# A change to a kernel

A Trainium2 kernel in raw Bass. Each change is traced through the code before it is run; then its result is given, and at the end why.

## The inputs

From the reference program:

~~~python
kernel_name = 'mk_vit_tower_d2_tok_img1024_r4_19e65e'
~~~

The reference program's inputs, by name, type and shape:

~~~text
x: float32 [16, 256, 256, 1]
L0_tok_Wa: float32 [1024, 1]
L0_tok_ba: float32 [1]
L0_tok_Wd1: float32 [3072, 3]
L0_tok_bd1: float32 [3]
L0_tok_Wd2: float32 [12288, 3]
L0_tok_bd2: float32 [3]
L0_tok_Wd3: float32 [49152, 3]
L0_tok_bd3: float32 [3]
L0_attn_W_attn: float32 [768, 256]
L0_attn_b_attn: float32 [768]
L0_attn_W_proj: float32 [256, 256]
L0_attn_b_proj: float32 [256]
L0_ffn_ln_gamma: float32 [256]
L0_ffn_ln_beta: float32 [256]
L0_ffn_fc1_q: int32 [256, 1024]
L0_ffn_fc1_scales: float32 [2, 1024]
L0_ffn_fc1_bias: float32 [1024]
L0_ffn_fc2_q: int32 [1024, 256]
L0_ffn_fc2_scales: float32 [8, 256]
L0_ffn_fc2_bias: float32 [256]
L1_attn_Wqkv: float32 [3072, 256]
L1_attn_bqkv: float32 [3072]
L1_attn_Wout: float32 [256, 1024]
L1_attn_bout: float32 [256]
L1_attn_rel_k_emb: float32 [129, 64]
L1_attn_rel_v_emb: float32 [129, 64]
L1_attn_alphas_raw: float32 [3, 16]
L1_ffn_gate_w: float32 [32, 256]
L1_ffn_gate_b: float32 [32]
L1_ffn_w1: float32 [32, 257, 1024]
L1_ffn_w2: float32 [32, 1025, 256]
~~~

## The kernel

This version passes the check below. Parts that the changes do not touch are left out, as marked.

~~~python
from contextlib import ExitStack
import concourse.bass as bass
from concourse import mybir
ALU = mybir.AluOpType
ACT = mybir.ActivationFunctionType
AX = mybir.AxisListType
F32 = mybir.dt.float32
BF16 = mybir.dt.bfloat16
I32 = mybir.dt.int32
P = 128
B = 16
T = 256
C = 256
NT = T // P
NC = C // P
EPS = 1e-5
NEG = -1e30
IMGS = 4
GROUPS = B // IMGS
RB = 32
BR = T // RB
LEVELS = 3
H0, D0, SLOT = 16, 16, 32
HPM = P // SLOT
MQ = H0 // HPM
F0 = 1024
NF = F0 // P
H1, D1 = 16, 64
INNER = H1 * D1
MAXREL = 64
TOPK = T // 4
ROUNDS = TOPK // 8
EXTW = 3 * P - 1
NREL = 2 * MAXREL + 1
PITCH = 3 * P
BAND = 2 * MAXREL - 1
ORDER = 3
E1, HID, K1 = 32, 1024, 8
NH = HID // P
WBUFS = 4
class Chain:
    def __init__(self, eng, sem):
        self.eng, self.sem, self.n = eng, sem, 0
    def step(self, ins):
        self.n += 1
        ins.then_inc(self.sem, 1)
        return self.n
    def link(self, ins):
        self.step(ins)
        self.eng.wait_ge(self.sem, self.n)
    def after(self, n):
        self.eng.wait_ge(self.sem, n)
def build(nc, A, out, stop="", dbg=None):
    with ExitStack() as ctx:
        def sb(name, shape, dt=F32):
            return ctx.enter_context(nc.sbuf_tensor(name, shape, dt))
        def sem(name):
            return ctx.enter_context(nc.semaphore(name))
        def dram(name, shape):
            return nc.dram_tensor(name, shape, F32, kind="Internal").ap()
        bank = [ctx.enter_context(nc.psum_tensor(f"bank{i}", [P, 512], F32)) for i in range(8)]
# ... lines 62 to 111 left out
        def bcast(ap, n=P):
            return ap.partition_broadcast(n)
# ... lines 114 to 139 left out
        with ExitStack() as stage:
            def ssb(name, shape, dt=F32):
                return stage.enter_context(nc.sbuf_tensor(name, shape, dt))
# ... lines 143 to 187 left out
                def load(g):
                    sp.dma_start(img[:, g % 2, :, :], A["x"][IMGS * g:IMGS * (g + 1)].rearrange(
                        "i (r k) c -> (i r) k c", k=BR)).then_inc(s_img[g % 2], 16)
# ... lines 191 to 237 left out
            def _(pe):
                pe.wait_ge(s_const, 16)
                for g in range(GROUPS):
                    pe.wait_ge(s_dots, g + 1)
                    pe.matmul(bank[0][:, 0:10], block_ones[:, :], dots[:, :], start=True,
                              stop=True).then_inc(s_sums, 1)
            @block.scalar
            def _(act):
                for g in range(GROUPS):
                    act.wait_ge(s_logit, g + 1)
                    act.activation(expo[:, :], logit[:, :], ACT.Exp).then_inc(s_exp, 1)
                act.wait_ge(s_load, 16 * len(loads))
                flat = alphas[:, :, :].rearrange("p k h -> p (k h)")
                act.activation(flat, flat, ACT.Exp, scale=-1.0).then_inc(s_exp, 1)
# ... lines 252 to 350 left out
        def bsem(name):
            body[name] = sem(name)
            return body[name]
# ... lines 354 to 368 left out
        pT0_ps = bsem("probsT0_in_psum")
        pT0_ready = bsem("probsT0_ready")
        o0_ps = bsem("heads0_in_psum")
# ... lines 372 to 402 left out
        av_ready = bsem("av_ready")
        mix_ready = bsem("orders_mixed")
        mT_ps = bsem("mixedT_in_psum")
        mT_ready = bsem("mixedT_ready")
        load_end = bsem("tail_tokens_loaded")
        r1_ps = bsem("projected1_in_psum")
        end_done = bsem("attention1_done")
        end_saved = bsem("attention1_saved")
        stats_end = bsem("tail_stats_ready")
        rstd_end_ready = bsem("tail_rstd_ready")
        xn_end_ready = bsem("tail_xn_ready")
        xnT_end_ps = bsem("tail_xnT_in_psum")
        xnT_end_ready = bsem("tail_xnT_ready")
        lg_ps = bsem("gate_logits_in_psum")
        gmax_ready = bsem("gate_max_ready")
        gexp_ready = bsem("gate_exp_ready")
        g_ready = bsem("gates_ready")
        gT_ps = bsem("gatesT_in_psum")
        gT_ready = bsem("gatesT_ready")
        mg_ps = bsem("merged_in_psum")
        mg_kept = bsem("merged_kept")
        body_sems = sorted(s.num for s in body.values())
        assert body_sems == list(range(body_sems[0], body_sems[0] + len(body_sems)))
        arrived = sem("engines_at_turn_end")
        go = {n: sem(f"next_turn_{n}") for n in ("pool", "act", "dve", "pe")}
        merged = sb("merged", [P, NC, E1, B])
        def turn_end(eng, name):
            eng.drain().then_inc(arrived, 1)
            eng.wait_ge(go[name], 1)
            eng.sem_clear(go[name])
        def all_turns(eng, turn):
            turn(0, None, None)
            turn(1, 0, None)
            with eng.Fori(1, B - 1) as b:
                turn(b + 1, b, b - 1)
            turn(None, B - 1, B - 2)
            turn(None, None, B - 1)
        class Counts:
            def __init__(self, nxt, now, old):
                self.f0, self.f1 = (1 if now is not None else H1), (H1 if nxt is not None else H1 - 1)
                self.pair0 = 1 if now is not None else H1 // 2
                self.g0, self.g1 = (-1 if old is not None else 0), (H1 - 2 if now is not None else -1)
            def fronts(self, h):
                return [h + 1] if self.f0 <= h + 1 <= self.f1 else []
            def rels_early(self, h):
                return [f for f in self.fronts(h) if f == self.f0]
            def rels_ahead(self, h):
                return [h + 2] if self.f0 < h + 2 <= self.f1 else []
            def makes_pair(self, h):
                return h % 2 == 0 and 2 * self.pair0 <= h + 2 <= self.f1
            def backs(self, h):
                return [h - 1] if self.g0 <= h - 1 <= self.g1 else []
            def f(self, f):
                return f - self.f0 + 1
            def g(self, g):
                return g - self.g0 + 1
            def f_like(self, f):
                return (f - self.f0) // 2 + 1
            def g_like(self, g):
                return (g - self.g0) // 2 + 1
        NORM0, TURN0, QK0, V0, V0_TAKE = 0, 2, 4, 8, 10
        PROJ1, ADD1, NORM_END, TURN_END, LOGITS = 12, 15, 16, 17, 18
        GMAX, GATES, GT, MERGE, MCOPY = 20, 22, 23, 24, 26
        HEADS0 = 9
        TURN_Y, PROJ0, ADD0 = 39, 40, 42
        NORM1, NORM2, TURN2, UP, DOWN, ADDF = 43, 44, 45, 46, 50, 54
        NORM3, TURN3, V1 = 55, 56, 57
        BANKS0 = (3, 7)
        BANKS_V = (0, 6, 3, 7)
        FH = NF // 2
        def step0(p):
            k = (p - HEADS0) * 2 // 3
            return k if p >= HEADS0 and HEADS0 + (3 * k + 1) // 2 == p else -99
        MIX_AT = {1: 3, 5: 0, 9: 1, 13: 2}
        TURN_AT = {2: 3, 7: 0, 11: 1, 15: 2}
        GROUP = H1 // 4
        with ExitStack() as stage:
            def ssb(name, shape, dt=F32):
                return stage.enter_context(nc.sbuf_tensor(name, shape, dt))
            big = ssb("big", [P, NF, T])
            qkT0, hid = big, big
            v1_next = big[:, :, :].rearrange("p (t a) n -> p t (a n)", t=NT)
            v0 = ssb("v0", [P, NT, C])
            nmax0 = ssb("nmax0", [P, 2, NT])
            sum0 = ssb("sum0", [P, NT, H0])
            rsum0 = ssb("rsum0", [P, NT, H0])
            probs0 = ssb("probs0", [P, 2, 3 * P])
            probsT0 = ssb("probsT0", [P, 2, 3 * P])
            y0 = ssb("y0", [P, NT, C])
            yT0 = ssb("yT0", [P, NC, T])
            qkT1 = ssb("qkT1", [P, 2, 2, T])
            v1 = ssb("v1", [P, NT, INNER])
            xnT1 = ssb("xnT1", [P, NC, T])
            rel_sb = ssb("rel_sb", [P, 2, NT, PITCH])
            rel_in = ssb("rel_in", [P, 2, NT, T])
            scores = ssb("scores", [P, 2, NT, T])
            work = ssb("work", [P, NT, T])
            top = ssb("top", [P, 2, NT, ROUNDS, 8])
            nmax1 = ssb("nmax1", [P, 2, NT])
            probs1 = ssb("probs1", [P, 2, NT, T])
            sum1 = ssb("sum1", [P, 2, NT])
            rsum1 = ssb("rsum1", [P, 2, NT])
            band = ssb("band", [P, 2, NT, P])
            bandT = ssb("bandT", [P, 2, NT, P])
            probsT1 = ssb("probsT1", [P, 2, NT, T])
            av = ssb("av", [P, ORDER, NT, INNER])
            mixT = ssb("mixT", [P, INNER // P, T])
            end = ssb("end", [P, NT, C])
            xn_end = ssb("xn_end", [P, NT, C])
            xnT_end = ssb("xnT_end", [P, NC, T])
            stats_e = ssb("stats_e", [P, NT, 6])
            meanvar_e = ssb("meanvar_e", [P, NT, 2])
            vareps_e = ssb("vareps_e", [P, NT])
            rstd_e = ssb("rstd_e", [P, NT])
            lg = ssb("lg", [E1, T])
            gsum = ssb("gsum", [E1, 4])
            top_g = ssb("top_g", [E1, 8])
            rest = ssb("rest", [E1, T])
            g_cur = ssb("g_cur", [E1, T])
            gT = ssb("gT", [P, NT, E1])
            block = stage.enter_context(nc.Block())
            @block.sync
            def _(sp):
                def turn(nxt, now, old):
                    n = Counts(nxt, now, old)
                    def rel_write(f):
                        sp.wait_ge(rel_ready, n.f(f))
                        if f - 2 >= n.f0:
                            sp.wait_ge(s1_ready, n.f(f - 2))
                        sp.dma_start(rel_scr[f % 2].rearrange("t p x -> p t x")[:, :, 0:EXTW],
                                     rel_sb[:, f % 2, :, 0:EXTW]).then_inc(rel_out[f % 2], 16)
                    def rel_read(f):
                        sp.wait_ge(rel_out[f % 2], 16 * n.f_like(f))
                        sp.dma_start(rel_in[:, f % 2, :, :], skewed(rel_scr, f % 2, P - 1, -1, T))\
                            .then_inc(rel_back[f % 2], 16)
                    def att_write(g):
                        if g >= 0:
                            sp.wait_ge(p1_ready, g + 1)
                        if g - 2 >= n.g0:
                            sp.wait_ge(att_back[g % 2], 16 * n.g_like(g - 2))
                            sp.wait_ge(wT_ps, n.g(g - 2))
                        sp.dma_start(att_scr[g % 2].rearrange("t p x -> p t x")[:, :, MAXREL:MAXREL + T],
                                     probs1[:, g % 2, :, :]).then_inc(att_out[g % 2], 16)
                    def att_read(g):
                        sp.wait_ge(att_out[g % 2], 16 * n.g_like(g))
                        sp.dma_start(band[:, g % 2, :, 0:BAND], skewed(att_scr, g % 2, 1, 1, BAND, P))\
                            .then_inc(att_back[g % 2], 16)
# ... lines 550 to 553 left out
                    for h in range(H1):
                        for g in n.backs(h):
                            att_write(g)
                        for f in n.rels_early(h):
                            rel_write(f)
                        for f in n.rels_ahead(h - 1):
                            rel_read(f)
                        for g in n.backs(h):
                            att_read(g)
                        for f in n.rels_early(h):
                            rel_read(f)
                        for f in n.rels_ahead(h):
                            rel_write(f)
                        if old is not None and h == MCOPY // 4:
                            sp.wait_ge(end_done, 1)
                            sp.dma_start(rows(h_att, old), end[:, :, :]).then_inc(end_saved, 16)
# ... lines 570 to 586 left out
            def _(pool):
                def turn(nxt, now, old):
                    n = Counts(nxt, now, old)
                    steps = [0]
                    def rstd_of(k):
                        pool.wait_ge(stats_ready, k + 1)
                        pool.tensor_tensor(rstd[:, :], vareps[:, :], mhalf[:, :], ALU.pow)\
                            .then_inc(rstd_ready, 1)
# ... lines 595 to 611 left out
                    for h in range(H1):
# ... lines 613 to 618 left out
                        for p in range(4 * h, 4 * h + 4):
                            if nxt is not None:
                                for k, at in enumerate((NORM0, NORM1, NORM2, NORM3)):
                                    if p == at:
                                        rstd_of(k)
                            if old is not None and p == ADD1:
                                pool.wait_ge(stats_end, 1)
                                pool.tensor_tensor(rstd_e[:, :], vareps_e[:, :], mhalf[:, :], ALU.pow)\
# ... lines 627 to 634 left out
            def _(pe):
                def turn_over(dst, src, done):
                    for c in range(NC):
                        for t in range(NT):
                            ins = pe.transpose(dst[:, c * T + t * P:c * T + (t + 1) * P],
                                               src(t, c), ident[:, :])
                    ins.then_inc(done, 1)
                def turn(nxt, now, old):
                    n = Counts(nxt, now, old)
                    def scores0(h):
                        m, at = h // HPM, SLOT * (h % HPM)
                        if h == 0:
                            pe.wait_ge(qk0_ready, MQ)
                        if h >= 2:
                            pe.wait_ge(p0_ready, h - 1)
                        ps = bank[BANKS0[h % 2]]
                        q = qkT0[at:at + D0, m, :]
                        k = qkT0[at:at + D0, MQ + m, :]
                        for col, tq, tk in ((0, 0, 0), (P, 1, 0), (2 * P, 1, 1)):
                            ins = pe.matmul(ps[:, col:col + P], q[:, tq * P:(tq + 1) * P],
                                            k[:, tk * P:(tk + 1) * P], start=True, stop=tq != tk)
                            if tq == tk:
                                ins = pe.matmul(ps[:, col:col + P], ident_b[:, :], causal[:, :],
                                                start=False, stop=True)
                        ins.then_inc(s0_ps, 1)
                    def probs_over0(h):
                        pe.wait_ge(p0_ready, h + 1)
                        if h == 0:
                            pe.wait_ge(v0_ready, 1)
                        else:
                            pe.wait_ge(pT0_ready, h)
                        if h % HPM == 0 and h:
                            pe.wait_ge(y0_ready, h // HPM)
                        for i in range(3):
                            ins = pe.transpose(bank[0][:, i * P:(i + 1) * P],
                                               probs0[:, h % 2, i * P:(i + 1) * P], ident[:, :])
                        ins.then_inc(pT0_ps, 1)
                    def attend0(h):
                        pe.wait_ge(pT0_ready, h + 1)
                        at = [3 * P + t * HPM * D0 + (h % HPM) * D0 for t in range(NT)]
                        o = [bank[0][:, a:a + D0] for a in at]
                        v = [v0[:, t, h * D0:(h + 1) * D0] for t in range(NT)]
                        pT = probsT0[:, h % 2, :]
                        pe.matmul(o[0], pT[:, 0:P], v[0], start=True, stop=True)
                        pe.matmul(o[1], pT[:, P:2 * P], v[0], start=True, stop=False)
                        pe.matmul(o[1], pT[:, 2 * P:3 * P], v[1], start=False, stop=True).then_inc(o0_ps, 1)
                    def layer0(p):
                        if p == TURN0:
                            pe.wait_ge(xn_ready, NT)
                            turn_over(bank[0], lambda t, c: xn[:, t, c * P:(c + 1) * P], xnT_ps)
                        if QK0 <= p < QK0 + MQ:
                            j = p - QK0
                            pe.wait_ge(xnT_ready, 1)
                            if j >= 2:
                                pe.wait_ge(qk0_ready, j - 1)
                            for m in (2 * j, 2 * j + 1):
                                for c in range(NC):
                                    ins = pe.matmul(bank[6 + j % 2][:, T * (m % 2):T * (m % 2 + 1)],
                                                    wqk0[:, c, m * P:(m + 1) * P], xnT[:, c, :],
                                                    start=(c == 0), stop=(c == NC - 1))
                            ins.then_inc(qk0_ps, 1)
                        if p == V0:
                            for t in range(NT):
                                for c in range(NC):
                                    ins = pe.matmul(bank[0][:, t * C:(t + 1) * C], xnT[:, c, t * P:(t + 1) * P],
                                                    wv0[:, c, :], start=(c == 0), stop=(c == NC - 1))
                            ins.then_inc(v0_ps, 1)
                        k = step0(p)
                        if 0 <= k < H0:
                            scores0(k)
                        if 0 <= k - 3 < H0:
                            attend0(k - 3)
                        if 0 <= k - 2 < H0:
                            probs_over0(k - 2)
                        if p == TURN_Y:
                            pe.wait_ge(y0_ready, MQ)
                            turn_over(bank[6], lambda t, c: y0[:, t, c * P:(c + 1) * P], yT0_ps)
                        if p == PROJ0:
                            pe.wait_ge(yT0_ready, 1)
                            for t in range(NT):
                                for c in range(NC):
                                    pe.matmul(bank[7][:, t * C:(t + 1) * C], yT0[:, c, t * P:(t + 1) * P],
                                              wp0[:, c, :], start=(c == 0), stop=False)
                                ins = pe.matmul(bank[7][:, t * C:(t + 1) * C], ones[0:1, :], bp0[:, :],
                                                start=False, stop=True)
                            ins.then_inc(r0_ps, 1)
                        if p == TURN2:
                            pe.wait_ge(xn_ready, 3 * NT)
                            turn_over(bank[6], lambda t, c: xn2[:, t, c * P:(c + 1) * P], xnT_ps)
                        if UP <= p < UP + NF // 2:
                            j = p - UP
                            pe.wait_ge(xnT_ready, 2)
                            if j >= 2:
                                pe.wait_ge(f1_ready, 2 * j - 2)
                            for f in (2 * j, 2 * j + 1):
                                for c in range(NC):
                                    ins = pe.matmul(bank[7 * (1 - j % 2)][:, T * (f % 2):T * (f % 2 + 1)],
                                                    fc1[:, c, f * P:(f + 1) * P], xnT[:, c, :],
                                                    start=(c == 0), stop=(c == NC - 1))
                            ins.then_inc(f1_ps, 1)
                        if DOWN <= p < DOWN + 2 * NT:
                            t, i = (p - DOWN) // 2, (p - DOWN) % 2
                            for f in range(i * FH, (i + 1) * FH):
                                if t == 0:
                                    pe.wait_ge(f1_ready, f + 1)
                                pe.matmul(bank[6][:, t * C:(t + 1) * C], hid[:, f, t * P:(t + 1) * P],
                                          fc2[:, f, :], start=(f == 0), stop=False)
                            if i:
                                pe.matmul(bank[6][:, t * C:(t + 1) * C], ones[0:1, :], fc2b[:, :],
                                          start=False, stop=True).then_inc(f2_ps, 1)
                        if p == TURN3:
                            pe.wait_ge(xn_ready, 4 * NT)
                            turn_over(bank[7], lambda t, c: xn[:, t, c * P:(c + 1) * P], xnT_ps)
                        if V1 <= p < V1 + 2 * NT:
                            t, i = (p - V1) // 2, (p - V1) % 2
                            pe.wait_ge(xnT_ready, 3)
                            for c in range(NC):
                                ins = pe.matmul(bank[BANKS_V[p - V1]][:, :], xnT[:, c, t * P:(t + 1) * P],
                                                wv1[:, c, i * 512:(i + 1) * 512],
                                                start=(c == 0), stop=(c == NC - 1))
                            ins.then_inc(v1_ps, 1)
                    def tail(p):
                        if p in (PROJ1, PROJ1 + 1):
                            t = p - PROJ1
                            pe.wait_ge(mT_ready, 1)
                            for j in range(INNER // P):
                                pe.matmul(bank[6][:, t * C:(t + 1) * C], mixT[:, j, t * P:(t + 1) * P],
                                          wo1[:, j, :], start=(j == 0), stop=False)
                            pe.matmul(bank[6][:, t * C:(t + 1) * C], ones[0:1, :], bo1[:, :],
                                      start=False, stop=True).then_inc(r1_ps, 1)
                        if p == TURN_END:
                            pe.wait_ge(xn_end_ready, NT)
                            turn_over(bank[6], lambda t, c: xn_end[:, t, c * P:(c + 1) * P], xnT_end_ps)
                        if p == LOGITS:
                            pe.wait_ge(xnT_end_ready, 1)
                            for c in range(NC):
                                ins = pe.matmul(bank[6][0:E1, 0:T], gate[:, c, :], xnT_end[:, c, :],
                                                start=(c == 0), stop=(c == NC - 1))
                            ins.then_inc(lg_ps, 1)
                        if p == GT:
                            pe.wait_ge(g_ready, 1)
                            for t in range(NT):
                                ins = pe.transpose(bank[6][:, t * E1:(t + 1) * E1], g_cur[:, t * P:(t + 1) * P],
                                                   ident[0:E1, 0:E1])
                            ins.then_inc(gT_ps, 1)
                        if p == MERGE:
                            pe.wait_ge(gT_ready, 1)
                            for c in range(NC):
# ... lines 783 to 786 left out
                            ins.then_inc(mg_ps, 1)
                    def rel(f):
                        at, j = D1 * (f % 2), f // 2
                        if now is None or j >= 1:
                            pe.wait_ge(qk1_ready, j if now is not None else 1)
                        q = qkT1[at:at + D1, j % 2, 0, :]
                        if f > n.f0:
                            pe.wait_ge(rel_ready, n.f(f - 1))
                        for t in range(NT):
                            ins = pe.matmul(bank[2][:, t * NREL:(t + 1) * NREL], q[:, t * P:(t + 1) * P],
                                            rel_k[at:at + D1, :], start=True, stop=True)
                        ins.then_inc(rel_ps, 1)
                    def front(f):
                        at, j = D1 * (f % 2), f // 2
                        q = qkT1[at:at + D1, j % 2, 0, :]
                        k = qkT1[at:at + D1, j % 2, 1, :]
                        if f > n.f0:
                            pe.wait_ge(s1_ready, n.f(f - 1))
                        for t in range(NT):
                            ins = pe.matmul(bank[1][:, t * T:(t + 1) * T], q[:, t * P:(t + 1) * P], k,
                                            start=True, stop=True)
                        ins.then_inc(s1_ps, 1)
                    def qk1(j, f):
                        if f >= n.f0:
                            pe.wait_ge(rel_ready, n.f(f))
                        if j == 1:
                            pe.wait_ge(xnT_moved, 1)
                        src = xnT1
                        if j == H1 // 2:
                            pe.wait_ge(xnT_ready, 3)
                            src = xnT
                        for i in range(2):
                            for c in range(NC):
                                at = i * INNER + (j % (H1 // 2)) * P
                                ins = pe.matmul(bank[2][:, i * T:(i + 1) * T], wqk1[:, c, at:at + P],
                                                src[:, c, :], start=(c == 0), stop=(c == NC - 1))
                        ins.then_inc(qk1_ps, 1)
                    def probs_over(g):
                        if g >= 0:
                            pe.wait_ge(p1_ready, g + 1)
                        if g > n.g0:
                            pe.wait_ge(pT1_ready, n.g(g - 1))
                        pe.wait_ge(mT_ready, mixes_before(g + 1, old)) if mixes_before(g + 1, old) else None
                        for kc in range(NT):
                            for t in range(NT):
                                ins = pe.transpose(bank[4][:, kc * T + t * P:kc * T + (t + 1) * P],
                                                   probs1[:, g % 2, t, kc * P:(kc + 1) * P], ident[:, :])
                        ins.then_inc(pT1_ps, 1)
                    def band_over(g):
                        pe.wait_ge(att_back[g % 2], 16 * n.g_like(g))
                        if g >= 0:
                            pe.wait_ge(low_ready, g + 1)
                        if g > n.g0:
                            pe.wait_ge(av_ready, ORDER * n.g(g - 1))
                        for t in range(NT):
                            ins = pe.transpose(bank[5][:, t * P:(t + 1) * P], band[:, g % 2, t, :], ident[:, :])
                        ins.then_inc(wT_ps, 1)
                    def order(g, k):
                        done = ORDER * (n.g(g) - 1) + k
                        if k == 0:
                            pe.wait_ge(pT1_ready, n.g(g))
                            pe.wait_ge(wT_ready, n.g(g))
                            if g == 0:
                                pe.wait_ge(v1_moved, 1)
                        if k:
                            pe.wait_ge(av_ready, done)
                        outs = []
                        for t in range(NT):
                            at = 2 * P + (done % 2) * P + t * D1
                            outs.append(bank[5][:, at:at + D1])
                            for kc in range(NT):
                                r = v1[:, kc, :] if k == 0 else av[:, k - 1, kc, :]
                                hh = g % H1
                                ins = pe.matmul(outs[t], probsT1[:, g % 2, kc, t * P:(t + 1) * P],
                                                r[:, hh * D1:(hh + 1) * D1], start=(kc == 0),
                                                stop=(k > 0 and kc == NT - 1))
                            if k == 0:
                                ins = pe.matmul(outs[t], bandT[:, g % 2, t, :], rel_v[:, :],
                                                start=False, stop=True)
                        ins.then_inc(av_ps, 1)
                    def mixed_over(h):
                        q = TURN_AT[h]
                        pe.wait_ge(mix_ready, NT * mixes_before(h + 1, old))
                        pe.wait_ge(pT1_ready, n.g(min(h - 1, n.g1)))
                        turn_over(bank[4], lambda t, c: av[:, 0, t, (2 * q + c) * P:(2 * q + c + 1) * P], mT_ps)
                    def point(p):
                        if old is not None:
                            tail(p)
                        if nxt is not None:
                            layer0(p)
                    for h in range(H1):
                        point(4 * h)
                        for f in n.rels_early(h):
                            rel(f)
                        for f in n.fronts(h):
                            front(f)
                        for g in n.backs(h):
                            probs_over(g)
                        point(4 * h + 1)
                        if n.makes_pair(h):
                            qk1(h // 2 + 1, h + 1)
                        for g in n.backs(h):
                            band_over(g)
                        for g in n.backs(h):
                            order(g, 0)
                        point(4 * h + 2)
                        for g in n.backs(h):
                            order(g, 1)
                        for f in n.rels_ahead(h):
                            rel(f)
                        point(4 * h + 3)
                        for g in n.backs(h):
                            order(g, 2)
                        if h in TURN_AT and (old if TURN_AT[h] == 3 else now) is not None:
                            mixed_over(h)
                    turn_end(pe, "pe")
                all_turns(pe, turn)
            @block.scalar
            def _(act):
                def leave(dst, src, done, **kw):
                    act.activation(dst, src, ACT.Copy, **kw).then_inc(done, 1)
                def turn(nxt, now, old):
                    n = Counts(nxt, now, old)
                    def exp0(h):
                        act.wait_ge(max0_ready, h + 1)
                        if h >= 2:
                            act.wait_ge(pT0_ps, h - 1)
                        ps = bank[BANKS0[h % 2]]
                        for t, a, z in ((0, 0, P), (1, P, 3 * P)):
                            ins = act.activation(probs0[:, h % 2, a:z], ps[:, a:z], ACT.Exp,
                                                 bias=nmax0[:, h % 2, t:t + 1], accum_out=sum0[:, t, h:h + 1])
                        ins.then_inc(p0_ready, 1)
                    def layer0(p):
                        if p == TURN0:
                            act.wait_ge(xnT_ps, 1)
                            leave(flat(xnT), bank[0][:, :], xnT_ready)
                        if QK0 <= p < QK0 + MQ:
                            j = p - QK0
                            if j == 0 and now is not None:
                                act.wait_ge(v1_moved, 1)
                            act.wait_ge(qk0_ps, j + 1)
                            for m in (2 * j, 2 * j + 1):
                                ins = act.activation(
                                    qkT0[:, m, :], bank[6 + j % 2][:, T * (m % 2):T * (m % 2 + 1)],
                                    ACT.Identity, bias=bqk0[:, m:m + 1], scale=1.0 / D0 if m < MQ else 1.0)
                            ins.then_inc(qk0_ready, 1)
                        k = step0(p)
                        if 0 <= k - 1 < H0:
                            exp0(k - 1)
                        if 0 <= k - 2 < H0:
                            h = k - 2
                            act.wait_ge(pT0_ps, h + 1)
                            if h >= 2:
                                act.wait_ge(o0_ps, h - 1)
                            leave(probsT0[:, h % 2, :], bank[0][:, 0:3 * P], pT0_ready)
                        if p == TURN_Y:
                            act.wait_ge(yT0_ps, 1)
                            leave(flat(yT0), bank[6][:, :], yT0_ready)
                        if p == TURN2:
                            act.wait_ge(xnT_ps, 2)
                            for c in range(NC):
                                ins = act.activation(xnT[:, c, :], bank[6][:, c * T:(c + 1) * T], ACT.Identity,
                                                     bias=beta[:, c:c + 1], scale=gamma[:, c:c + 1])
                            ins.then_inc(xnT_ready, 1)
                        if UP <= p < UP + NF // 2:
                            j = p - UP
                            act.wait_ge(f1_ps, j + 1)
                            for f in (2 * j, 2 * j + 1):
                                act.activation(hid[:, f, :], bank[7 * (1 - j % 2)][:, T * (f % 2):T * (f % 2 + 1)],
                                               ACT.Silu, bias=fc1b[:, f:f + 1]).then_inc(f1_ready, 1)
                        if p == TURN3:
                            act.wait_ge(xnT_ps, 3)
                            leave(flat(xnT), bank[7][:, :], xnT_ready)
                    def tail(p):
                        if p == TURN_END:
                            act.wait_ge(xnT_end_ps, 1)
                            leave(flat(xnT_end), bank[6][:, :], xnT_end_ready)
                        if p == GMAX:
                            act.wait_ge(gmax_ready, 1)
                            act.activation(lg[:, :], lg[:, :], ACT.Exp, bias=gsum[:, 0:1],
                                           accum_out=gsum[:, 1:2]).then_inc(gexp_ready, 1)
                        if p == GT:
                            act.wait_ge(gT_ps, 1)
                            leave(flat(gT), bank[6][:, 0:NT * E1], gT_ready)
                    def rel_leave(f):
                        act.wait_ge(rel_ps, n.f(f))
                        if f - 2 >= n.f0:
                            act.wait_ge(rel_out[f % 2], 16 * n.f_like(f - 2))
                        for t in range(NT):
                            low, high = P - 1 - MAXREL + P * t, P - 1 + MAXREL + P * t
                            dst, src = rel_sb[:, f % 2, t, :], bank[2][:, t * NREL:(t + 1) * NREL]
                            act.activation(dst[:, 0:low], src[:, 0:1].to_broadcast([P, low]), ACT.Copy)
                            act.activation(dst[:, high + 1:EXTW],
                                           src[:, NREL - 1:NREL].to_broadcast([P, EXTW - high - 1]), ACT.Copy)
                            ins = act.activation(dst[:, low:high + 1], src, ACT.Copy)
                        ins.then_inc(rel_ready, 1)
                    def qk_out(j):
                        act.wait_ge(qk1_ps, j if now is not None else 1)
                        for i in range(2):
                            m = i * (INNER // P) + j % (H1 // 2)
                            ins = act.activation(qkT1[:, j % 2, i, :], bank[2][:, i * T:(i + 1) * T],
                                                 ACT.Identity, bias=bqk1[:, m:m + 1],
                                                 scale=1.0 if i == 0 else D1 ** -0.5)
                        ins.then_inc(qk1_ready, 1)
                    def exp1(h):
                        act.wait_ge(max1_ready, h + 1)
                        if h - 2 >= n.g0:
                            act.wait_ge(pT1_ps, n.g(h - 2))
                            act.wait_ge(att_out[h % 2], 16 * n.g_like(h - 2))
                        for t in range(NT):
                            ins = act.activation(probs1[:, h % 2, t, :], scores[:, h % 2, t, :], ACT.Exp,
                                                 bias=nmax1[:, h % 2, t:t + 1])
                        ins.then_inc(e1_ready, 1)
                    def av_out(g, k):
                        done = ORDER * (n.g(g) - 1) + k
                        act.wait_ge(av_ps, done + 1)
                        for t in range(NT):
                            at = 2 * P + (done % 2) * P + t * D1
                            hh = g % H1
                            ins = act.activation(av[:, k, t, hh * D1:(hh + 1) * D1], bank[5][:, at:at + D1],
                                                 ACT.Copy, scale=rsum1[:, g % 2, t:t + 1])
                        ins.then_inc(av_ready, 1)
                    def point(p):
                        if old is not None:
                            tail(p)
                        if nxt is not None:
                            layer0(p)
                    if now is not None:
                        leave(flat(xnT1), flat(xnT), xnT_moved)
                        if nxt is not None:
                            act.wait_ge(xnT_moved, 1)
                    for h in range(H1):
                        point(4 * h)
                        for f in n.rels_early(h):
                            rel_leave(f)
                        for g in n.backs(h):
                            act.wait_ge(pT1_ps, n.g(g))
                            leave(flat(probsT1[:, g % 2]), bank[4][:, :], pT1_ready)
                        if now is not None:
                            exp1(h)
                        point(4 * h + 1)
                        if n.makes_pair(h):
                            qk_out(h // 2 + 1)
                        for g in n.backs(h):
                            act.wait_ge(wT_ps, n.g(g))
                            leave(flat(bandT[:, g % 2]), bank[5][:, 0:NT * P], wT_ready)
                        for g in n.backs(h):
                            av_out(g, 0)
                        point(4 * h + 2)
                        for g in n.backs(h):
                            av_out(g, 1)
                        for f in n.rels_ahead(h):
                            rel_leave(f)
                        point(4 * h + 3)
                        for g in n.backs(h):
                            av_out(g, 2)
                        if h in TURN_AT and (old if TURN_AT[h] == 3 else now) is not None:
                            q = TURN_AT[h]
                            act.wait_ge(mT_ps, mixes_before(h + 1, old))
                            leave(flat(mixT[:, 2 * q:2 * q + 2]), bank[4][:, :], mT_ready)
                    turn_end(act, "act")
                all_turns(act, turn)
            @block.vector
            def _(dve):
                def turn(nxt, now, old):
                    n = Counts(nxt, now, old)
                    ch = Chain(dve, dve_steps)
                    def norm_stats(src, st, mv, ve, done):
                        for t in range(NT):
                            ch.step(dve.bn_stats(st[:, t, :], src[:, t, :]))
                        ch.after(ch.n)
                        for t in range(NT):
                            ch.step(dve.bn_aggr(mv[:, t, :], st[:, t, :]))
                        ch.after(ch.n)
                        dve.tensor_scalar(ve[:, :], mv[:, :, 1], EPS, None, ALU.add).then_inc(done, 1)
                    def norm_apply(k, src, dst, mv, rs, ready, done):
                        dve.wait_ge(ready, k + 1)
                        for t in range(NT):
                            dve.tensor_scalar(dst[:, t, :], src[:, t, :], mv[:, t, 0:1], rs[:, t:t + 1],
                                              ALU.subtract, ALU.mult).then_inc(done, 1)
                        dve.wait_ge(done, NT * (k + 1))
                    def stats0(src):
                        norm_stats(src, stats, meanvar, vareps, stats_ready)
                    def apply0(k, src, dst):
                        norm_apply(k, src, dst, meanvar, rstd, rstd_ready, xn_ready)
                    def layer0(p):
                        if p == NORM0:
                            dve.wait_ge(load_cur, 16)
                            stats0(cur)
                        if p == NORM0 + 1:
                            apply0(0, cur, xn)
                        if p == V0_TAKE:
                            dve.wait_ge(v0_ps, 1)
                            for t in range(NT):
                                ins = dve.tensor_tensor(v0[:, t, :], bank[0][:, t * C:(t + 1) * C], bv0[:, :],
                                                        ALU.add)
                            ins.then_inc(v0_ready, 1)
                        k = step0(p)
                        if 0 <= k - 1 < H0:
                            h = k - 1
                            dve.wait_ge(s0_ps, h + 1)
                            if h >= 2:
                                dve.wait_ge(p0_ready, h - 1)
                            for t, a, z in ((0, 0, P), (1, P, 3 * P)):
                                ins = dve.tensor_reduce(nmax0[:, h % 2, t:t + 1], bank[BANKS0[h % 2]][:, a:z], AX.X,
                                                        ALU.max, negate=True)
                            ins.then_inc(max0_ready, 1)
                        if 0 <= k - 4 < H0 and (k - 4) % HPM == HPM - 1:
                            q = (k - 4) // HPM
                            hs = slice(q * HPM, (q + 1) * HPM)
                            dve.wait_ge(p0_ready, (q + 1) * HPM)
                            ch.link(dve.reciprocal(rsum0[:, :, hs], sum0[:, :, hs]))
                            dve.wait_ge(o0_ps, (q + 1) * HPM)
                            dve.tensor_tensor(
                                y0[:, :, :].rearrange("p t (h d) -> p t h d", d=D0)[:, :, hs, :],
                                bank[0][:, 3 * P:4 * P].rearrange("p (t h d) -> p t h d", t=NT, d=D0),
                                rsum0[:, :, hs].unsqueeze(3).to_broadcast([P, NT, HPM, D0]), ALU.mult)\
                                .then_inc(y0_ready, 1)
                        if p == ADD0:
                            dve.wait_ge(r0_ps, 1)
                            ch.link(dve.tensor_tensor(flat(cur), flat(cur), bank[7][:, :], ALU.add))
                            stats0(cur)
                        if p == NORM1:
                            apply0(1, cur, xn)
                            stats0(xn)
                        if p == NORM2:
                            apply0(2, xn, xn2)
                            ch.link(dve.tensor_tensor(flat(cur), flat(cur), flat(xn), ALU.add))
                        if p == ADDF:
                            dve.wait_ge(f2_ps, NT)
                            dve.scalar_tensor_tensor(out=flat(cur), in0=bank[6][:, :], scalar=0.5, in1=flat(cur),
                                                     op0=ALU.mult, op1=ALU.add).then_inc(cur_done, 1)
                            dve.wait_ge(cur_done, 1)
                            stats0(cur)
                        if p == NORM3:
                            apply0(3, cur, xn)
                    def take_v1():
                        for t in range(NT):
                            for i in range(2):
                                dve.wait_ge(v1_ps, 2 * t + i + 1)
                                dve.tensor_tensor(v1_next[:, t, i * 512:(i + 1) * 512], bank[BANKS_V[2 * t + i]][:, :],
                                                  bv1[:, i * 512:(i + 1) * 512], ALU.add)
                    def tail(p):
                        if p == ADD1:
                            dve.wait_ge(load_end, 16)
                            dve.wait_ge(r1_ps, NT)
                            dve.tensor_tensor(flat(end), flat(end), bank[6][:, :], ALU.add).then_inc(end_done, 1)
                            dve.wait_ge(end_done, 1)
                            norm_stats(end, stats_e, meanvar_e, vareps_e, stats_end)
                        if p == NORM_END:
                            norm_apply(0, end, xn_end, meanvar_e, rstd_e, rstd_end_ready, xn_end_ready)
                        if p == GMAX:
                            dve.wait_ge(lg_ps, 1)
                            ch.link(dve.tensor_scalar(lg[:, :], bank[6][0:E1, 0:T], gate_b[:, :], None, ALU.add))
                            dve.tensor_reduce(gsum[:, 0:1], lg[:, :], AX.X, ALU.max, negate=True)\
                                .then_inc(gmax_ready, 1)
                        if p == GATES:
                            dve.wait_ge(gexp_ready, 1)
                            ch.link(dve.reciprocal(gsum[:, 2:3], gsum[:, 1:2]))
# ... lines 1146 to 1148 left out
                            dve.tensor_tensor(g_cur[:, :], lg[:, :], rest[:, :], ALU.subtract).then_inc(g_ready, 1)
                        if p == MCOPY:
                            dve.wait_ge(mg_ps, 1)
                            dve.tensor_copy(merged[:, :, :, bass.ds(old, 1)].rearrange("p c e b -> p (c e) b"),
                                            bank[6][:, 0:NC * E1].rearrange("p (n b) -> p n b", b=1))\
                                .then_inc(mg_kept, 1)
                    def point(p):
                        if old is not None:
                            tail(p)
                        if nxt is not None:
                            layer0(p)
                    def add_rel(f):
                        dve.wait_ge(s1_ps, n.f(f))
                        dve.wait_ge(rel_back[f % 2], 16 * n.f_like(f))
                        if f >= 2 and now is not None:
                            dve.wait_ge(e1_ready, f - 1)
                        dve.tensor_tensor(flat(scores[:, f % 2]), bank[1][:, :], flat(rel_in[:, f % 2]), ALU.add)\
                            .then_inc(s1_ready, 1)
                    def threshold(h):
# ... lines 1168 to 1172 left out
                        for r in range(ROUNDS):
# ... lines 1174 to 1188 left out
                            if r % 2:
                                point(4 * h + r // 2)
                    def select(h):
                        dve.wait_ge(e1_ready, h + 1)
# ... lines 1193 to 1211 left out
                    for h in range(H1):
                        if now is not None:
                            threshold(h)
                        else:
                            for p in range(4 * h, 4 * h + 4):
                                point(p)
                        for f in n.fronts(h):
                            add_rel(f)
# ... lines 1220 to 1228 left out
        with ExitStack() as stage:
            def ssb(name, shape, dt=F32):
                return stage.enter_context(nc.sbuf_tensor(name, shape, dt))
# ... lines 1232 to 1254 left out
            TURNS = E1 // WBUFS
# ... lines 1256 to 1259 left out
                def load_up(j, e):
                    sp.dma_start(w1[j][:, :, :], A["w1"][bass.ds(e, 1), 0:C, :].rearrange(
                        "e (c p) n -> p (e c) n", p=P)).then_inc(w1_loaded[j], 16)
                def load_down(j, e):
                    sp.dma_start(w2[j][:, :, :], A["w2"][bass.ds(e, 1), 0:HID, :].rearrange(
                        "e (c p) n -> p (e c) n", p=P)).then_inc(w2_loaded[j], 16)
# ... lines 1266 to 1274 left out
                def load_tokens(b):
                    sp.dma_start(tokens[:, b % 4, :, :], h_att[b * T:(b + 1) * T, :].rearrange(
                        "(t p) c -> p t c", p=P)).then_inc(tok_loaded[b % 4], 16)
# ... lines 1278 to 1290 left out
                    def up(j):
                        e = i * WBUFS + j
                        pe.wait_ge(w1_loaded[j], i * 16 + 16)
                        if j >= 2:
                            pe.wait_ge(biased, i * WBUFS + j - 1)
                        for k in range(NH):
                            for c in range(NC):
                                ins = pe.matmul(bank[j % 2][:, k * B:(k + 1) * B], w1[j][:, c, k * P:(k + 1) * P],
                                                merged[:, c, bass.ds(e, 1), :].rearrange("p e b -> p (e b)"),
                                                start=(c == 0), stop=(c == NC - 1))
                        ins.then_inc(up_ps, 1)
# ... lines 1302 to 1335 left out
                    def bias_up(j):
                        e = i * WBUFS + j
                        dve.wait_ge(up_ps, e + 1)
                        if j >= 2:
                            dve.wait_ge(gelu_ready, i * WBUFS + j - 1)
                        dve.tensor_tensor(act_in[:, j % 2, :, :],
                                          bank[j % 2][:, 0:NH * B].rearrange("p (k b) -> p k b", b=B),
                                          b1_all[:, bass.ds(e, 1), :].rearrange("p e k -> p (e k)")
                                          .unsqueeze(2).to_broadcast([P, NH, B]), ALU.add).then_inc(biased, 1)
# ... lines 1345 to 1384 left out
def rows_of(j):
    return BR * C >> 2 * j
def flat(x):
    a = x if isinstance(x, bass.AP) else x[tuple(slice(None) for _ in x.shape)]
    return a.rearrange("p a b -> p (a b)")
def rows(x, b):
    return x[bass.ds(b * T, T), :].rearrange("(t p) c -> p t c", p=P)
def mixes_before(h, old):
    return sum(at < h for at in (2, 7, 11, 15)) - (old is None and h > 2)
def skewed(scr, half, col, step, n, tile_step=0):
    a = scr[half].rearrange("t p x -> p t x")
    return bass.AP(tensor=a.tensor, offset=a.offset + col,
                   ap=[[PITCH + step, P], [P * PITCH + tile_step, NT], [1, n]])
def finish_copy(nc, ctx, src, out, sem):
    s = sem("copied")
    with nc.Block() as block:
        @block.sync
        def _(sp):
            sp.dma_start(out.rearrange("b t c -> (b t) c"), src).then_inc(s, 16)
            sp.wait_ge(s, 16)
def layout(inputs):
# ... lines 1406 to 1415 left out
    wqk = np.zeros((C, 2 * MQ * HPM, SLOT), w.dtype)
    wqk[:, :, :D0] = w[:2 * C].T.reshape(C, 2 * H0, D0)
    a["wqk0"] = wqk.reshape(C, -1)
    bqk = np.zeros((2 * H0, SLOT), b.dtype)
    bqk[:, :D0] = b[:2 * C].reshape(2 * H0, D0)
    a["bqk0"] = np.ascontiguousarray(bqk.reshape(2 * MQ, P).T)
    a["wv0"] = np.ascontiguousarray(w[2 * C:].T)
# ... lines 1423 to 1453 left out
def kernel(**inputs):
# ... lines 1455 to 1460 left out
    aps = {k[3:]: nc.dram_tensor(k, v.shape, _mybir.dt.from_np(v.dtype), kind="ExternalInput").ap()
           for k, v in arrays.items()}
    out = nc.dram_tensor("out_tokens", (B, T, C), _mybir.dt.from_np(_np.dtype("float32")),
# ... lines 1464 to 1468 left out
~~~

## The check

Each version is built for the chip and then run in the instruction-level simulator with its race detector on. The run must end, and the outputs must be finite and agree with the reference within bounds. A version can fail by a data race, a semaphore race, a deadlock, NaN or inf, wrong values, a read of memory that it has not written, or a refusal by the build. The simulator fills memory that was never written with NaN and refuses most reads of bytes that still belong to an earlier tile.

## Change 1, to the kernel above

~~~diff
--- before.py
+++ after.py
@@ -464,7 +464,7 @@
         PROJ1, ADD1, NORM_END, TURN_END, LOGITS = 12, 15, 16, 17, 18
         GMAX, GATES, GT, MERGE, MCOPY = 20, 22, 23, 24, 26
         HEADS0 = 9
-        TURN_Y, PROJ0, ADD0 = 39, 40, 42
+        TURN_Y, PROJ0, ADD0 = 38, 39, 41
         NORM1, NORM2, TURN2, UP, DOWN, ADDF = 43, 44, 45, 46, 50, 54
         NORM3, TURN3, V1 = 55, 56, 57
         BANKS0 = (3, 7)
@@ -702,10 +702,10 @@
                         k = step0(p)
                         if 0 <= k < H0:
                             scores0(k)
+                        if 0 <= k - 2 < H0:
+                            probs_over0(k - 2)
                         if 0 <= k - 3 < H0:
                             attend0(k - 3)
-                        if 0 <= k - 2 < H0:
-                            probs_over0(k - 2)
                         if p == TURN_Y:
                             pe.wait_ge(y0_ready, MQ)
                             turn_over(bank[6], lambda t, c: y0[:, t, c * P:(c + 1) * P], yT0_ps)
@@ -875,25 +875,25 @@
                         if nxt is not None:
                             layer0(p)
                     for h in range(H1):
-                        point(4 * h)
                         for f in n.rels_early(h):
                             rel(f)
                         for f in n.fronts(h):
                             front(f)
                         for g in n.backs(h):
                             probs_over(g)
-                        point(4 * h + 1)
+                        point(4 * h)
                         if n.makes_pair(h):
                             qk1(h // 2 + 1, h + 1)
+                        point(4 * h + 1)
                         for g in n.backs(h):
                             band_over(g)
                         for g in n.backs(h):
                             order(g, 0)
+                        for f in n.rels_ahead(h):
+                            rel(f)
                         point(4 * h + 2)
                         for g in n.backs(h):
                             order(g, 1)
-                        for f in n.rels_ahead(h):
-                            rel(f)
                         point(4 * h + 3)
                         for g in n.backs(h):
                             order(g, 2)
@@ -1016,7 +1016,6 @@
                         if nxt is not None:
                             act.wait_ge(xnT_moved, 1)
                     for h in range(H1):
-                        point(4 * h)
                         for f in n.rels_early(h):
                             rel_leave(f)
                         for g in n.backs(h):
@@ -1024,19 +1023,20 @@
                             leave(flat(probsT1[:, g % 2]), bank[4][:, :], pT1_ready)
                         if now is not None:
                             exp1(h)
-                        point(4 * h + 1)
+                        point(4 * h)
                         if n.makes_pair(h):
                             qk_out(h // 2 + 1)
+                        point(4 * h + 1)
                         for g in n.backs(h):
                             act.wait_ge(wT_ps, n.g(g))
                             leave(flat(bandT[:, g % 2]), bank[5][:, 0:NT * P], wT_ready)
                         for g in n.backs(h):
                             av_out(g, 0)
+                        for f in n.rels_ahead(h):
+                            rel_leave(f)
                         point(4 * h + 2)
                         for g in n.backs(h):
                             av_out(g, 1)
-                        for f in n.rels_ahead(h):
-                            rel_leave(f)
                         point(4 * h + 3)
                         for g in n.backs(h):
                             av_out(g, 2)
~~~

### Trace

1. The hunks in order.
   - Constants: `TURN_Y, PROJ0, ADD0` move from 39, 40, 42 to 38, 39, 41. They concern y0, yT0, banks 6 and 7, `yT0_ps`, `yT0_ready` and `r0_ps`.
   - PE `layer0`: `probs_over0(k - 2)` now comes before `attend0(k - 3)`. It touches bank 0, probs0, probsT0, `pT0_ps`, `pT0_ready`, `o0_ps` and `y0_ready`.
   - PE loop: `point(4 * h)` moves behind rel, front and probs_over; `point(4 * h + 1)` moves behind qk1; `rel` of `rels_ahead` moves before `point(4 * h + 2)`. Banks 1, 2 and 4.
   - ACT loop, two hunks: the same moves for rel_leave, exp1 and qk_out.

2. Constants. `step0` gives k at p = 9 + (3k+1)//2, so k=18 is at p=36 and k=19 is at p=38. The last attend0(15) is at k=18. DVE's last y0 product, `0 <= k - 4 < H0` with k=19, is at p=38. Is TURN_Y at 38 too early? PE runs `pe.wait_ge(y0_ready, MQ)` first, and DVE reaches its multiply at p=38 without needing yT0. PROJ0 waits on `yT0_ready`, and ADD0 waits on `r0_ps`. Those waits cover the earlier points.

3. Loop moves in the first turn, `turn(0, None, None)`. Counts gives f0=16, f1=16, pair0=8, g0=0, g1=-1. Fronts exist only at h=15, a pair only at h=14, and backs never. Up to p=20 only `point` runs on PE and ACT, so the loop moves alter nothing there.

4. The swap, first trips. At k=2 PE issues scores0(2) and probs_over0(0). At k=3 (p=14) it issues scores0(3), then probs_over0(1), then attend0(0). probs_over0(1) waits `pT0_ready` 1, and its last transpose raises `pT0_ps` to 2. attend0(0) then waits `pT0_ready` 1, already met, and writes bank 0 columns 384 up.

5. Can ACT read bank 0 while attend0(0) writes it? At k=3 ACT waits `pT0_ps` 2 and runs `leave(probsT0[:, h % 2, :], bank[0][:, 0:3 * P], pT0_ready)`. For h=1 the guard `if h >= 2` skips `o0_ps`; for h=2 it asks only for `o0_ps` 1, while attend0(1) is the matmul beside it. Previously attend0(h-1) stood before the transposes whose count ACT awaits. Now nothing orders the two. The columns differ (0–383 against 384 and up), but the bank and quadrants are the same; the Trainium skill's PSUM page states that a TensorE write meeting a ScalarE access in one bank and quadrant collides even at disjoint columns. Whether they overlap in time depends on timing: three 16-column matmuls follow at once, while ACT must first receive the semaphore. This is an open hazard.

6. The bytes of probsT0: does ACT's leave(2) overwrite slot 0 before attend0(0) has read it? It waits `o0_ps` 1, which the last matmul of attend0(0) raises. Those bytes are protected.

7. A middle trip, k=6 (p=18): PE runs scores0(6), then probs_over0(4), then attend0(3). probs_over0(4) has h % HPM = 0 and executes `pe.wait_ge(y0_ready, h // HPM)`, that is `y0_ready` ≥ 1. Who raises it? DVE at k=7 (p=20), q=0, runs `dve.wait_ge(o0_ps, (q + 1) * HPM)`, that is `o0_ps` ≥ 4, before the multiply with `.then_inc(y0_ready, 1)`. By then attend0(0) to attend0(2), at k=3, 4 and 5, have raised `o0_ps` to 3. The fourth increment belongs to attend0(3), which now sits behind the waiting PE instruction.

8. Could something else release it? The printed lines show no other increment of `y0_ready` or `o0_ps`, and this is the first turn, so no earlier layer-0 heads have run. The TensorE page says its queue lets only LDWEIGHTS pass ahead, with MATMULs in program order; attend0(3) cannot pass the wait. PE waits for DVE and DVE for PE: a closed cycle on every schedule. Formerly attend0(3) came first and the wait could be met.

9. Remaining places, later turns: `rel(f)` before `point(4 * h + 2)` keeps its `rel_ready` wait, and rel_leave moves alike on ACT. front, probs_over and exp1 keep their semaphore waits. The deciding lines of `threshold` and `select` are partly left out, but the run does not come that far.

10. Weighing. The bank 0 hazard arises earlier, at head 1, and could be reported as a race if the detector counts unordered accesses to one bank. The cycle at head 4 is certain on every schedule. The forecast is that the run stops in turn 0, with PE at `y0_ready` ≥ 1 and DVE at `o0_ps` ≥ 4.

Verdict before the run: it deadlocks (chance of passing: 2 in 100).

### Result

The version failed with a data race.

~~~text
PsumBankConflict: PSUM bank conflict (core 0): Activation READ(bank0) and the earlier PE WRITE(bank0) both use PSUM bank 0, partitions 0-31, and nothing orders them: the earlier instruction is PE instruction #57 and engine Activation is only synchronized with PE instructions through #54.
Prior Instruction I-1506 :  PE Matmult out=[dt.float32@bank0_set+448:[[512, 128], [1, 16]]] in=[dt.float32@v0_set+256:[[512, 128], [1, 16]], dt.float32@probsT0_set+256:[[768, 128], [1, 128]]] start_tensor_calc=False stop_tensor_calc=True tile_size=(128, 128) tile_position=(0, 0)  update:S[heads0_in_psum]++1
Current Instruction I-4600 : ACT Activation wait:S[probsT0_in_psum]>=2 out=[dt.float32@probsT0_set+384:[[768, 128], [1, 384]]] in=[dt.float32@bank0_set:[[512, 128], [1, 384]], 0, 1, 0] func=ActivationFunctionType.Copy  update:S[probsT0_ready]++1
~~~

## Trying a fix

Step 5 found it: PE's `attend0(0)` writes bank0+448 (#57), while ACT's head 1 `leave`, released by `probsT0_in_psum` 2, orders PE only through #54. The matmuls must precede the awaited transposes; restoring that order also removes step 7's cycle, which an added wait would not.

~~~diff
--- before.py
+++ after.py
@@ -703,8 +703,8 @@
                         if 0 <= k < H0:
                             scores0(k)
+                        if 0 <= k - 3 < H0:
+                            attend0(k - 3)
                         if 0 <= k - 2 < H0:
                             probs_over0(k - 2)
-                        if 0 <= k - 3 < H0:
-                            attend0(k - 3)
                         if p == TURN_Y:
                             pe.wait_ge(y0_ready, MQ)
~~~

Each `pT0_ps` count again follows the preceding head's matmuls, and `attend0(3)` raises `o0_ps` to 4 before PE waits for `y0_ready`. The loop moves and earlier projection points stay. The main risk is ACT's `point(4 * h)` behind `exp1(h)`: DVE point 22 needs ACT point 20, so `max1_ready` must rise early in `threshold`, whose deciding lines are left out. It likely rises with the first round's maximum. Chance of passing: 83 in 100.

The patched version passed the check.

The pass confirms the restored PE order and that the loop moves and earlier projection points build and run with it; neither was tested alone, and no chip ran it. This cures the race and gives up the swap. "The matmuls must precede the awaited transposes" holds for the cycle as long as the `y0_ready` wait stands in front of those transposes; ACT waiting for `o0_ps` ≥ h before `leave` would order the reported pair too. The forecast's timing of `max1_ready` was a guess at left-out lines.

## Why change 1 failed

Two engines that touch one PSUM bank and quadrant have to be ordered, whatever the columns; the Trainium skill's PSUM page gives the rule. Before the change, the preceding head's matmuls stood in front of the transposes that ACT awaits, and matmuls complete in program order. A chip is exposed too: the page measures `PSUM_COLLISION` for overlapping TensorE writes and ScalarE reads. Whether these two overlap there is not run.

The trace in hindsight. Step 5 found the exact pair, but called it "an open hazard" because overlap "depends on timing". Step 10 then ranked it below the cycle, making it conditional on "if the detector counts unordered accesses to one bank". That was the wrong step. The check names a race detector, and the result shows that it reports unordered accesses to one bank without asking whether they overlap in time. The pair comes at head 1, three heads before the wait in step 7, so the race was the result to forecast.

The cycle of steps 7 and 8 is sound on the printed lines. No run showed it, because the simulator stopped earlier. The patched version lacks it, since `attend0(3)` again precedes `pe.wait_ge(y0_ready, h // HPM)`.

To carry over. When two PE blocks sharing a PSUM bank are swapped around a semaphore increment, list which writes the reader's wait still covers. Under a race detector, forecast a report at the first pair of unordered accesses by two different engines to the same bank and quadrant, even at disjoint columns, before weighing any deadlock that comes later.
